# Re-timing the shared-bank task tables of the fused scan, with the routing placement step changed to suit

A Trainium2 kernel in raw Bass, reviewed for correctness before it was run.

## The reference

~~~python
import numpy as np
import jax
import jax.numpy as jnp
def _softmax(x, axis=-1):
    return jax.nn.softmax(x, axis=axis)
def _gelu(x):
    return jax.nn.gelu(x, approximate=True)
def _silu(x):
    return jax.nn.silu(x)
def _sigmoid(x):
    return jax.nn.sigmoid(x)
def _layernorm(x, axis=-1, eps=1e-05):
    m = jnp.mean(x, axis=axis, keepdims=True)
    v = jnp.var(x, axis=axis, keepdims=True)
    return (x - m) / jnp.sqrt(v + eps)
def _scatter_add(tgt, idx, src, axis=0):
    return tgt.at[idx].add(src)
def _segment_sum(src, seg, n):
    return jax.ops.segment_sum(src, seg, n)
kernel_name = 'mk_seq_postln_d1_jaxref_r4_ce2c85'
def setup_inputs(seed: int=0):
    np.random.seed(seed)
    _w = jnp.asarray
    def _L0_attn_setup():
        import jax, jax.numpy as jnp
        import numpy as np
        from jax import lax
        D_MODEL = 256
        D_STATE = 16
        D_CONV = 4
        D_INNER = 2 * D_MODEL
        def _selective_scan(u, dt, A, Bm, Cm):
            dA = jnp.exp(jnp.einsum('bld,dn->bldn', dt, A))
            dB = jnp.einsum('bld,bln->bldn', dt, Bm)
            batch, L, D = u.shape
            N = A.shape[1]
            h0 = jnp.zeros((batch, D, N), dtype=u.dtype)
            def step(h, inp):
                dA_i, dB_i, u_i, C_i = inp
                h = dA_i * h + dB_i * u_i[:, :, None]
                y = jnp.einsum('bdn,bn->bd', h, C_i)
                return (h, y)
            xs = (jnp.moveaxis(dA, 1, 0), jnp.moveaxis(dB, 1, 0), jnp.moveaxis(u, 1, 0), jnp.moveaxis(Cm, 1, 0))
            _, ys = lax.scan(step, h0, xs)
            return jnp.moveaxis(ys, 0, 1)
        key = jax.random.key(seed)
        ks = jax.random.split(key, 8)
        s = 0.02
        x = jax.random.normal(ks[0], (2, 256, D_MODEL), dtype=jnp.float32)
        W_in = jax.random.normal(ks[1], (2 * D_INNER, D_MODEL), dtype=jnp.float32) * s
        W_conv = jax.random.normal(ks[2], (D_INNER, 1, D_CONV), dtype=jnp.float32) * s
        b_conv = jnp.zeros((D_INNER,), dtype=jnp.float32)
        W_dt = jax.random.normal(ks[3], (D_INNER, D_INNER), dtype=jnp.float32) * s
        b_dt = jnp.zeros((D_INNER,), dtype=jnp.float32)
        W_B = jax.random.normal(ks[4], (D_STATE, D_INNER), dtype=jnp.float32) * s
        W_C = jax.random.normal(ks[5], (D_STATE, D_INNER), dtype=jnp.float32) * s
        A_log = jnp.log(jnp.tile(jnp.arange(1, D_STATE + 1, dtype=jnp.float32), (D_INNER, 1)))
        W_out = jax.random.normal(ks[6], (D_MODEL, D_INNER), dtype=jnp.float32) * s
        return {'x': x, 'W_in': W_in, 'W_conv': W_conv, 'b_conv': b_conv, 'W_dt': W_dt, 'b_dt': b_dt, 'W_B': W_B, 'W_C': W_C, 'A_log': A_log, 'W_out': W_out}
    _L0_attn_in = _L0_attn_setup()
    def _L0_ffn_setup():
        import jax, jax.numpy as jnp
        import numpy as np
        H = 256
        E = 32
        I = 128
        TOP_K = 6
        IS = 256
        NORM_MIN = 1e-12
        B, S = (2, 256)
        key = jax.random.key(seed)
        ks = jax.random.split(key, 8)
        sc = 0.02
        return {'hidden_states': jax.random.normal(ks[0], (B, S, H), jnp.float32), 'router_weight': jax.random.normal(ks[1], (E, H), jnp.float32) * sc, 'e_score_bias': jnp.zeros((E,), jnp.float32), 'gate_up_proj': jax.random.normal(ks[2], (E, 2 * I, H), jnp.float32) * sc, 'down_proj': jax.random.normal(ks[3], (E, H, I), jnp.float32) * sc, 'shared_gate_w': jax.random.normal(ks[4], (IS, H), jnp.float32) * sc, 'shared_up_w': jax.random.normal(ks[5], (IS, H), jnp.float32) * sc, 'shared_down_w': jax.random.normal(ks[6], (H, IS), jnp.float32) * sc}
    _L0_ffn_in = _L0_ffn_setup()
    _d = {'L0_attn_x': _L0_attn_in['x'], 'L0_attn_W_in': _L0_attn_in['W_in'], 'L0_attn_W_conv': _L0_attn_in['W_conv'], 'L0_attn_b_conv': _L0_attn_in['b_conv'], 'L0_attn_W_dt': _L0_attn_in['W_dt'], 'L0_attn_b_dt': _L0_attn_in['b_dt'], 'L0_attn_W_B': _L0_attn_in['W_B'], 'L0_attn_W_C': _L0_attn_in['W_C'], 'L0_attn_A_log': _L0_attn_in['A_log'], 'L0_attn_W_out': _L0_attn_in['W_out'], 'L0_ffn_router_weight': _L0_ffn_in['router_weight'], 'L0_ffn_e_score_bias': _L0_ffn_in['e_score_bias'], 'L0_ffn_gate_up_proj': _L0_ffn_in['gate_up_proj'], 'L0_ffn_down_proj': _L0_ffn_in['down_proj'], 'L0_ffn_shared_gate_w': _L0_ffn_in['shared_gate_w'], 'L0_ffn_shared_up_w': _L0_ffn_in['shared_up_w'], 'L0_ffn_shared_down_w': _L0_ffn_in['shared_down_w']}
    _x0 = _d['L0_attn_x']
    _d['L0_attn_x'] = jax.random.normal(jax.random.fold_in(jax.random.key(seed), 1), (1, 4096, 256), dtype=_x0.dtype)
    del _x0
    return _d
def reference(L0_attn_x, L0_attn_W_in, L0_attn_W_conv, L0_attn_b_conv, L0_attn_W_dt, L0_attn_b_dt, L0_attn_W_B, L0_attn_W_C, L0_attn_A_log, L0_attn_W_out, L0_ffn_router_weight, L0_ffn_e_score_bias, L0_ffn_gate_up_proj, L0_ffn_down_proj, L0_ffn_shared_gate_w, L0_ffn_shared_up_w, L0_ffn_shared_down_w):
    def _L0_attn_ref(x, W_in, W_conv, b_conv, W_dt, b_dt, W_B, W_C, A_log, W_out):
        import jax, jax.numpy as jnp
        import numpy as np
        from jax import lax
        D_MODEL = 256
        D_STATE = 16
        D_CONV = 4
        D_INNER = 2 * D_MODEL
        def _selective_scan(u, dt, A, Bm, Cm):
            dA = jnp.exp(jnp.einsum('bld,dn->bldn', dt, A))
            dB = jnp.einsum('bld,bln->bldn', dt, Bm)
            batch, L, D = u.shape
            N = A.shape[1]
            h0 = jnp.zeros((batch, D, N), dtype=u.dtype)
            def step(h, inp):
                dA_i, dB_i, u_i, C_i = inp
                h = dA_i * h + dB_i * u_i[:, :, None]
                y = jnp.einsum('bdn,bn->bd', h, C_i)
                return (h, y)
            xs = (jnp.moveaxis(dA, 1, 0), jnp.moveaxis(dB, 1, 0), jnp.moveaxis(u, 1, 0), jnp.moveaxis(Cm, 1, 0))
            _, ys = lax.scan(step, h0, xs)
            return jnp.moveaxis(ys, 0, 1)
        batch, L, _ = x.shape
        xz = x @ W_in.T
        x_in, z = jnp.split(xz, 2, axis=-1)
        xc = jnp.moveaxis(x_in, 1, 2)
        xc = lax.conv_general_dilated(xc, W_conv, (1,), [(D_CONV - 1, 0)], dimension_numbers=('NCH', 'OIH', 'NCH'), feature_group_count=D_INNER)
        xc = xc + b_conv[None, :, None]
        xc = jax.nn.silu(xc)
        x_conv = jnp.moveaxis(xc, 1, 2)
        dt = jax.nn.softplus(x_conv @ W_dt.T + b_dt)
        Bm = x_conv @ W_B.T
        Cm = x_conv @ W_C.T
        A = -jnp.exp(A_log)
        y = _selective_scan(x_conv, dt, A, Bm, Cm)
        out = y * jax.nn.silu(z)
        return out @ W_out.T
    def _L0_ffn_ref(hidden_states, router_weight, e_score_bias, gate_up_proj, down_proj, shared_gate_w, shared_up_w, shared_down_w):
        import jax, jax.numpy as jnp
        import numpy as np
        H = 256
        E = 32
        I = 128
        TOP_K = 6
        IS = 256
        NORM_MIN = 1e-12
        B, S = (2, 256)
        b, s, h = hidden_states.shape
        x = hidden_states.reshape(-1, h)
        T = x.shape[0]
        shared_out = jax.nn.silu(x @ shared_gate_w.T) * (x @ shared_up_w.T) @ shared_down_w.T
        xf = x.astype(jnp.float32)
        router_logits = xf @ router_weight.T
        routing_weights = jax.nn.softmax(router_logits, axis=-1)
        corrected = routing_weights + e_score_bias
        _, top_idx = jax.lax.top_k(corrected, TOP_K)
        top_w = jnp.take_along_axis(routing_weights, top_idx, axis=-1)
        top_w = top_w / jnp.clip(top_w.sum(axis=-1, keepdims=True), NORM_MIN)
        top_w = top_w.astype(x.dtype)
        combine = jnp.zeros((T, E), x.dtype).at[jnp.arange(T)[:, None], top_idx].add(top_w)
        gu = jnp.einsum('th,eih->tei', x, gate_up_proj)
        gate, up = jnp.split(gu, 2, axis=-1)
        hmid = jax.nn.silu(gate) * up
        y = jnp.einsum('tei,ehi->teh', hmid, down_proj)
        out = jnp.einsum('teh,te->th', y, combine) + shared_out
        return out.reshape(b, s, h)
    x = L0_attn_x
    x = _layernorm(x + _L0_attn_ref(x, L0_attn_W_in, L0_attn_W_conv, L0_attn_b_conv, L0_attn_W_dt, L0_attn_b_dt, L0_attn_W_B, L0_attn_W_C, L0_attn_A_log, L0_attn_W_out), axis=-1)
    x = _layernorm(x + _L0_ffn_ref(x, L0_ffn_router_weight, L0_ffn_e_score_bias, L0_ffn_gate_up_proj, L0_ffn_down_proj, L0_ffn_shared_gate_w, L0_ffn_shared_up_w, L0_ffn_shared_down_w), axis=-1)
    return x
_drawn_inputs = setup_inputs
def setup_inputs(seed=0):
    import zlib
    import numpy as np
    out = dict(_drawn_inputs(seed))
    spreads = {'L0_attn_b_conv': (0.0, 0.8),
     'L0_attn_b_dt': (0.0, 0.8),
     'L0_ffn_e_score_bias': (0.0, 0.8)}
    factors = {'L0_attn_W_in': 8.0,
     'L0_attn_W_conv': 8.0,
     'L0_attn_W_dt': 8.0,
     'L0_attn_W_B': 8.0,
     'L0_attn_W_C': 8.0,
     'L0_attn_A_log': 8.0,
     'L0_attn_W_out': 8.0,
     'L0_ffn_router_weight': 8.0,
     'L0_ffn_gate_up_proj': 8.0,
     'L0_ffn_down_proj': 8.0,
     'L0_ffn_shared_gate_w': 3.378,
     'L0_ffn_shared_up_w': 3.342,
     'L0_ffn_shared_down_w': 3.347}
    for name, (base, spread) in spreads.items():
        noise = np.random.default_rng([zlib.crc32(name.encode()), seed]).standard_normal(out[name].shape)
        drawn = base * np.exp(spread * noise) if base else spread * noise
        out[name] = jnp.asarray(drawn.astype(out[name].dtype))
    for name, factor in factors.items():
        out[name] = (out[name] * factor).astype(out[name].dtype)
    return out
~~~

## The kernel before

This version passed the check below.

Parts that the change does not touch are left out, as marked.

~~~python
from contextlib import ExitStack
import concourse.bass as bass
from concourse import mybir
F32 = mybir.dt.float32
BF16 = mybir.dt.bfloat16
I32 = mybir.dt.int32
U32 = mybir.dt.uint32
ALU = mybir.AluOpType
ACT = mybir.ActivationFunctionType
AX = mybir.AxisListType
P = 128
D = 256
DI = 512
NST = 16
TAPS = 4
L = 4096
CH = 512
NCH = L // CH
KD = D // P
KI = DI // P
TS = CH // P
NT = L // P
E = 32
EI = 128
TOPK = 6
LN_EPS = 1e-5
NEVER, ZAPPED = -3.0e38, -3.2e38
NORM_MIN = 1e-12
CAP = L + P
NTILE = (L * TOPK) // P + E - 1 + 1
BC = 2 * NST
SW = 2 * NST
MH = KI // 2
HD = DI // 2
PE_STEPS = {
    0: [("RX", 0), ("RX", 1)], 1: [("IN", 0), ("IN", 1)], 2: [("IN", 2)], 3: [("IN", 3)],
    4: [("LG", 1), ("Z", 0)], 6: [("Z", 1)], 7: [("Z", 2)], 8: [("Z", 3)],
    9: [("RK", 0)], 10: [("GT", 0), ("GT", 1)],
    11: [("GT", 2), ("GT", 3), ("BC", 0)], 13: [("DT", 0)], 15: [("DT", 1)], 17: [("DT", 2)], 19: [("DT", 3)],
    21: [("OUT", 0)], 23: [("OUT", 1)],
}
LONG = {"BC", "DT"}
AHEAD = {"IN", "BC", "DT"}
BEHIND = {"GT", "OUT"}
LATE = {"RX", "LG", "RK", "PROB", "CHOOSE", "PLACE", "SCATTER"}
ACT_STEPS = {
    1: [("RX", 0), ("RX", 1)], 2: [("IN", 0)], 3: [("IN", 1)], 4: [("IN", 2)], 5: [("IN", 3)],
    6: [("PROB", 0), ("Z", 0)], 7: [("Z", 1)], 8: [("Z", 2)], 9: [("Z", 3), ("TANH", 0)],
    10: [("TANH", 1), ("TANH", 2)], 11: [("TANH", 3), ("GT", 0)], 12: [("GT", 1), ("GT", 2)], 13: [("GT", 3)],
    14: [("BC", 0)], 16: [("DT", 0)], 17: [("ABS", 0)], 18: [("DT", 1), ("EXP", 0)], 19: [("ABS", 1)],
    20: [("DT", 2), ("EXP", 1)], 21: [("ABS", 2)], 22: [("DT", 3), ("EXP", 2)], 23: [("ABS", 3)],
    24: [("EXP", 3)], 25: [("LN", 0)], 26: [("LN", 1)], 27: [("LN", 2)], 28: [("LN", 3)],
}
VE_STEPS = {
    1: [("GATE", 1)], 5: [("LG", 1)],
    6: [("CONV", 0), ("CONV", 1)], 7: [("Z", 0), ("CONV", 2), ("CONV", 3)], 8: [("CHOOSE", 0), ("Z", 1)],
    9: [("Z", 2)], 10: [("PLACE", 0), ("Z", 3)], 11: [("SILU", 0), ("SILU", 1)], 12: [("SILU", 2), ("SILU", 3)],
    15: [("BC", 0)], 17: [("GATE", 0)], 24: [("OUT", 0)], 26: [("OUT", 1), ("STATS", 0)],
    27: [("SOFT", 0)], 28: [("SOFT", 1)], 29: [("SOFT", 2)], 30: [("SOFT", 3), ("NORM", 0)],
}
AFTER = BEHIND | LATE | {"STATS", "NORM", "RSTD"}
POOL_STEPS = {s: [("SCATTER", k) for k in range((s - 11) * TS * TOPK // 21, (s - 10) * TS * TOPK // 21)]
              for s in range(11, SW)}
POOL_STEPS[SW - 3] += [("RSTD", 0)]
AGAIN = 100
MOVED = ("OUT", "STATS", "NORM", "RSTD")
def last_steps(steps, more):
    kept = {s: [u for u in of if u[0] not in MOVED] for s, of in steps.items()}
    return {s: kept.get(s, []) + more.get(s, []) for s in range(SW)}
LAST = {id(steps): last_steps(steps, more) for steps, more in (
    (PE_STEPS, {14: [("OUT", 0)], 15: [("OUT", 1)], 20: [("RX", AGAIN), ("RX", AGAIN + 1)], 22: [("LG", AGAIN + 1)],
                26: [("RK", AGAIN)]}),
    (ACT_STEPS, {21: [("RX", AGAIN), ("RX", AGAIN + 1)], 24: [("PROB", AGAIN)]}),
    (VE_STEPS, {16: [("OUT", 0)], 17: [("OUT", 1), ("STATS", 0)], 19: [("NORM", 0)], 23: [("LG", AGAIN + 1)],
                25: [("CHOOSE", AGAIN)], 27: [("PLACE", AGAIN)]}),
    (POOL_STEPS, {18: [("RSTD", 0)]}),
)}
AHEAD_TOO = AHEAD | {"TANH", "ABS", "EXP", "LN", "CONV", "SILU", "SOFT"}
BEHIND_TOO = BEHIND | {"STATS", "NORM", "RSTD"}
PROLOGUE = [("IN", m) for m in range(KI)] + [("BC", 0)] + [("DT", m) for m in range(KI)]
EPILOGUE = ([("GT", m) for m in range(KI)] + [("OUT", 0), ("OUT", 1)] + [("RX", 0), ("RX", 1), ("LG", 1), ("RK", 0)]
            + [("TOTAL", 1)])
def bank(use):
    return (use[1] + (use[0] == "DT")) % 2
def tasks(steps, s, ahead, behind, late):
    if not ahead:
        steps = LAST[id(steps)]
    return [u for u in steps.get(s, []) if (ahead or u[0] not in AHEAD_TOO) and (behind or u[0] not in BEHIND_TOO)
            and (late or u[0] not in LATE)]
def chunk_of(u, c, par):
    if u[0] in AHEAD_TOO:
        return c + 1, 1 - par
    if u[0] in BEHIND_TOO or (u[0] in LATE and u[1] >= AGAIN):
        return c - 1, 1 - par
    if u[0] in LATE:
        return c - 2, par
    return c, par
def body_uses(b, when):
    return [u for s in range(SW) for u in tasks(PE_STEPS, s, *when) if bank(u) == b]
def px_base(b, c):
    base = len([u for u in PROLOGUE if bank(u) == b])
    if isinstance(c, int) and c < 2:
        return base + (len(body_uses(b, (True, False, False))) if c else 0)
    return (base + len(body_uses(b, (True, False, False))) + len(body_uses(b, (True, True, False)))
            + (c - 2) * len(body_uses(b, (True, True, True))))
def use_no(u, c, when):
    b = bank(u)
    if isinstance(c, str) and c == "prologue":
# ... lines 109 to 113 left out
def transposes_of(u, c, when):
    if u[0] == "OUT":
        return [use_no(("GT", KI - 2 + v), c, when) for v in (0, 1)]
    if u[0] == "LG":
        return [use_no(("RX", u[1] - 1 + v), c, when) for v in (0, 1)]
    return None
def wait(eng, sem, value):
# ... lines 121 to 131 left out
class AfterScan:
    def __init__(self, nc, ctx, A):
        def sb(name, shape, dt=F32):
            return ctx.enter_context(nc.sbuf_tensor(name, shape, dt))
        def sem(name):
            return ctx.enter_context(nc.semaphore(name))
# ... lines 138 to 150 left out
        self.bias = sb("bias", [P, E])
        self.region = sb("region", [P, E])
        self.tri_f = sb("tri_f", [P, P])
        self.tri = sb("tri", [P, P], BF16)
        self.ones = sb("ones", [P, P], BF16)
        self.prob = sb("prob", [P, NT, E])
        self.rank = sb("rank", [P, NT, E])
        self.mask = sb("mask", [P, NT, E], BF16)
        self.masks = sb("masks", [P, E], BF16)
        self.msum = sb("msum", [P, E])
        self.corr = sb("corr", [P, TS, E + 2])
        self.zap = sb("zap", [P, TS, E + 2])
        self.top = sb("top", [P, TS, 8])
        self.rs = sb("rs", [P, TS])
        self.rows_at = sb("rows_at", [P, 2, TS, TOPK], U32)
        self.px = ctx.enter_context(nc.psum_tensor("px", [P, 2, CH], F32))
        self.x1_d = nc.dram_tensor("x1_rows", (L, D), F32, kind="Internal").ap()
        self.rows_d = nc.dram_tensor("expert_rows", (E * CAP, D), F32, kind="Internal").ap()
        self.s_xr = sem("xr_landed")
        self.s_route = sem("routing_constants_landed")
        self.px_full = [sem(f"px_full{i}") for i in range(2)]
        self.px_free = [sem(f"px_free{i}") for i in range(2)]
        self.g_done = sem("g_done")
        self.ln_step = sem("ln_step")
        self.seen = sem("wait_seen")
        self.var_done = sem("var_done")
        self.rstd_done = sem("rstd_done")
# ... lines 178 to 186 left out
    def load_constants(self, sp, A):
        for dst, src in (
            (self.w_r[:], A["router_T"].rearrange("(k p) e -> p k e", p=P)),
            (self.bias[:], A["router_bias"].partition_broadcast(P)),
            (self.region[:], A["region1"].partition_broadcast(P)),
            (self.tri_f[:], A["before"]),
        ):
# ... lines 194 to 198 left out
    def tensor_use(self, pe, u, q, qpar, i, before=None):
# ... lines 200 to 202 left out
        px = self.px
        if kind == "GT" and m == 0:
            pe.wait_ge(self.g_done, 2 * TS * (q + 1))
        if kind == "RX" and m == 0:
            pe.wait_ge(self.x1_done, TS * (q + 1))
        if kind == "OUT" and m == 0 or kind == "LG":
            for v in (0, 1):
                pe.wait_ge(self.px_free[v], before[v] + 1)
        if kind == "RK":
            pe.wait_ge(self.mask_done, q + 1)
        wait(pe, self.px_free[b], i)
        if kind in ("GT", "RX"):
            for t in range(TS):
                src = self.g[:, t, m * P:(m + 1) * P] if kind == "GT" else self.x1[:, qpar, t, m * P:(m + 1) * P]
                mm = pe.transpose(px[:, b, t * P:(t + 1) * P], src, self.ident[:])
        elif kind == "OUT":
            for t in range(2):
                ts = 2 * m + t
                for k in range(KI):
                    mm = pe.matmul(px[:, b, t * D:(t + 1) * D], self.gT[:, k, ts * P:(ts + 1) * P], self.w_out[:, k, :],
                                   start=(k == 0 and t == 0), stop=(k == KI - 1), skip_group_check=True)
        elif kind == "LG":
            pe.wait_ge(self.s_route, 16 * 4)
            for t in range(TS):
                for k in range(KD):
                    mm = pe.matmul(px[:, b, t * E:(t + 1) * E], self.x1T[:, k, t * P:(t + 1) * P], self.w_r[:, k, :],
                                   start=(k == 0 and t == 0), stop=(k == KD - 1), skip_group_check=True)
        elif kind == "RK":
            for t in range(TS):
                terms = [(self.ones, self.masks[:])]
                terms += [(self.ones, self.mask[:, bass.ds(q * TS + v, 1), :]) for v in range(t)]
                terms += [(self.tri, self.mask[:, bass.ds(q * TS + t, 1), :])]
                for n, (lhsT, rhs) in enumerate(terms):
                    mm = pe.matmul(px[:, b, t * E:(t + 1) * E], lhsT[:], rhs, start=(n == 0 and t == 0),
                                   stop=(n == len(terms) - 1), skip_group_check=True)
        else:
            pe.wait_ge(self.rows_ready, q + 1)
            mm = pe.matmul(px[:, b, 0:E], self.ones[:], self.masks[:], start=True, stop=True)
        mm.then_inc(self.px_full[b], 1)
    def scalar_task(self, act, u, q, i):
        kind, m = u
        m = m % AGAIN
        b = bank(u)
        if kind == "PROB":
            act.wait_ge(self.logits_read, q + 1)
            pr = self.prob[:, bass.ds(q * TS, TS), :]
            act.activation(pr, pr, ACT.Exp).then_inc(self.exp_done, 1)
            return
        act.wait_ge(self.px_full[b], i + 1)
        dst = self.gT[:, m, :] if kind == "GT" else self.x1T[:, m, :]
        act.activation(dst, self.px[:, b, :], ACT.Copy).then_inc(self.px_free[b], 1)
    def pool_task(self, pool, u, q, qpar):
        kind, m = u
        m = m % AGAIN
        if kind == "RSTD":
            pool.wait_ge(self.var_done, q + 1)
            pool.tensor_tensor(self.rstd[:], self.var[:], self.half_c[:], ALU.pow).then_inc(self.rstd_done, 1)
        else:
            if m == 0:
                pool.wait_ge(self.rows_ready, q + 1)
                pool.sem_inc(self.seen, 1)
            t, k = m // TOPK, m % TOPK
            pool.indirect_dma_start(self.rows_d, bass.IndirectOffsetOnAxis(self.rows_at[:, qpar, t, k:k + 1], 0),
                                    self.x1[:, qpar, t, :], None).then_inc(self.scattered[qpar], 16)
    ROUTE_STEPS = 15
    def vector_task(self, ve, u, q, qpar, i):
        kind, m = u
        m = m % AGAIN
        b = bank(u)
        x1, xr, mv, stats = self.x1, self.xr, self.mv, self.stats
        here = bass.ds(q * TS, TS)
        prob = self.prob[:, here, :]
        slots, zap, top, rs = self.corr[:, :, 0:E], self.zap[:, :, 0:E], self.top, self.rs
        px3 = self.px[:, b, 0:TS * E].rearrange("p (t e) -> p t e", e=E)
        def then(ins):
            self.n += 1
            ins.then_inc(self.route, 1)
            ve.wait_ge(self.route, self.ROUTE_STEPS * q + self.n)
            ve.sem_inc(self.seen, 1)
        def rows(a):
            return a.unsqueeze(2).to_broadcast([P, TS, E])
        def cols(a):
            return a.unsqueeze(1).to_broadcast([P, TS, E])
        if kind == "OUT":
            ve.wait_ge(self.px_full[b], i + 1)
            ve.wait_ge(self.s_xr, 16 * (q + 1))
            r = xr[:, 2 * m:2 * m + 2, :]
            ve.tensor_tensor(r, self.px[:, b, :].rearrange("p (t d) -> p t d", t=2), r,
                             ALU.add).then_inc(self.px_free[b], 1)
        elif kind == "STATS":
            for v in (0, 1):
                ve.wait_ge(self.px_free[bank(("OUT", v))], i[v] + 1)
            for t in range(TS):
                ve.bn_stats(stats[:, t, :], xr[:, t, :]).then_inc(self.ln_step, 1)
            ve.wait_ge(self.ln_step, 2 * TS * q + TS)
            ve.sem_inc(self.seen, 1)
            for t in range(TS):
                ve.bn_aggr(mv[:, t, :], stats[:, t, :]).then_inc(self.ln_step, 1)
            ve.wait_ge(self.ln_step, 2 * TS * (q + 1))
            ve.tensor_scalar(self.var[:], mv[:, :, 1], LN_EPS, None, ALU.add).then_inc(self.var_done, 1)
        elif kind == "NORM":
            ve.wait_ge(self.rstd_done, q + 1)
            if not (isinstance(q, int) and q < 2):
                ve.wait_ge(self.x1_stored, 16 * (q - 1))
                ve.wait_ge(self.scattered[qpar], (q - qpar) * (8 * TS * TOPK))
            for t in range(TS):
                ve.tensor_scalar(x1[:, qpar, t, :], xr[:, t, :], mv[:, t, 0:1], self.rstd[:, t:t + 1],
                                 ALU.subtract, ALU.mult).then_inc(self.x1_done, 1)
        elif kind == "LG":
            self.n = 0
            ve.wait_ge(self.px_full[b], i + 1)
            then(ve.tensor_reduce(rs[:], px3, AX.X, ALU.max))
            ins = ve.tensor_tensor(prob, px3, rows(rs[:]), ALU.subtract)
            ins.then_inc(self.px_free[b], 1)
            ve.wait_ge(self.px_free[b], i + 1)
            ve.sem_inc(self.logits_read, 1)
        elif kind == "CHOOSE":
            ve.wait_ge(self.exp_done, q + 1)
            ve.sem_inc(self.seen, 1)
            then(ve.tensor_reduce(rs[:], prob, AX.X, ALU.add))
            then(ve.reciprocal(rs[:], rs[:]))
            then(ve.tensor_tensor(prob, prob, rows(rs[:]), ALU.mult))
            then(ve.tensor_tensor(slots, prob, cols(self.bias[:]), ALU.add))
            for t in range(TS):
                last = ve.max(top[:, t, :], self.corr[:, t, 0:E])
            then(last)
            then(ve.memset(top[:, :, TOPK:], NEVER))
            for t in range(TS):
                last = ve.match_replace(self.zap[:, t, :], top[:, t, :], self.corr[:, t, :], ZAPPED)
            then(last)
            ve.tensor_tensor(self.mask[:, here, :], zap, slots, ALU.not_equal).then_inc(self.mask_done, 1)
        elif kind == "PLACE":
            rank, mask = self.rank[:, here, :], self.mask[:, here, :]
            ve.wait_ge(self.px_full[b], i + 1)
            ve.tensor_copy(rank, px3).then_inc(self.px_free[b], 1)
            then(ve.tensor_tensor(zap, px3, cols(self.region[:]), ALU.add))
            then(ve.tensor_tensor(slots, zap, mask, ALU.mult))
            for t in range(TS):
                last = ve.max(top[:, t, :], self.corr[:, t, 0:E])
            then(last)
            if not (isinstance(q, int) and q < 2):
                ve.wait_ge(self.scattered[qpar], (q - qpar) * (8 * TS * TOPK))
            then(ve.tensor_scalar(self.rows_at[:, qpar], top[:, :, 0:TOPK], -1.0, None, ALU.add))
            then(ve.tensor_reduce(self.msum[:], mask.rearrange("p t e -> p e t"), AX.X, ALU.add))
            then(ve.tensor_tensor(self.msum[:], self.msum[:], self.masks[:], ALU.add))
            then(ve.tensor_copy(self.masks[:], self.msum[:]))
            ve.sem_inc(self.rows_ready, 1)
            assert self.n == self.ROUTE_STEPS, self.n
    def vector_constants(self, ve):
        ve.memset(self.half_c[:], -0.5)
        ve.memset(self.ones[:], 1.0)
        ve.memset(self.masks[:], 0.0)
        ve.memset(self.corr[:, :, E:], NEVER)
        ve.wait_ge(self.s_route, 16 * 4)
        ve.tensor_copy(self.tri[:], self.tri_f[:])
def mamba(nc, A, after):
    with ExitStack() as ctx:
        def sb(name, shape, dt=F32):
            return ctx.enter_context(nc.sbuf_tensor(name, shape, dt))
        def sem(name):
            return ctx.enter_context(nc.semaphore(name))
        g, xr, ident, w_out = after.g, after.xr, after.ident, after.w_out
        px, px_full, px_free, g_done = after.px, after.px_full, after.px_free, after.g_done
        w_in = sb("w_in", [P, KD, 2 * DI])
        w_dt = sb("w_dt", [P, KI, DI])
        w_bc = sb("w_bc", [P, KI, 3 * BC])
        w_conv = sb("w_conv", [P, KI, TAPS])
        b_conv = sb("b_conv", [P, KI])
        b_dt = sb("b_dt", [P, KI])
        a_neg = sb("a_neg", [P, KI, NST])
        sel_f = sb("sel_f", [3 * BC, BC])
        sel = sb("sel", [3 * BC, BC], BF16)
        xT = sb("xT", [P, 2, KD, CH])
        xin = sb("xin", [P, KI, TAPS - 1 + CH])
        u_sb = sb("u", [P, KI, CH])
        scr = sb("scr", [P, KI, CH])
        vb = sb("vb", [P, KI, CH])
        dt = sb("dt", [P, 2, KI, CH])
        dtu = sb("dtu", [P, KI, CH])
        dbu = sb("dbu", [P, 2, MH, CH])
        h = sb("h", [P, 2, MH, CH])
# ... lines 384 to 387 left out
        brow = scr[0:NST, 1, :]
        bc3 = sb("bc3", [3 * BC, 2, CH], BF16)
        bcr = scr[0:3 * BC, 0, :]
        b_dram = nc.dram_tensor("b_rows", (2, NST, CH), F32, kind="Internal").ap()
        carry = sb("carry", [P, NST, KI])
        y_ps = ctx.enter_context(nc.psum_tensor("y_ps", [P, TS, HD], F32))
        da_ps = ctx.enter_context(nc.psum_tensor("da_ps", [P, 2, CH], F32))
        cb_ps = ctx.enter_context(nc.psum_tensor("cb_ps", [P, 2, CH], F32))
# ... lines 396 to 422 left out
        NW = 10
        @block.sync
        def _(sp):
# ... lines 426 to 445 left out
            def spread_rows(q, qpar):
# ... lines 447 to 449 left out
                for n in range(NST):
                    wait(sp, dbu_done, SW * q - NST + n + 1)
                    sp.dma_start(bb[:, n, :], b_dram[qpar, n].partition_broadcast(P)).then_inc(bb_landed[n], 16)
            def load_xT(q, qpar):
# ... lines 454 to 476 left out
        def _(pe):
            def part(u, k0, k1, q, qpar, i):
                kind, m = u
                b = bank(u)
                out = px[:, b, :]
                last = k1 == (KD if kind in ("IN", "Z") else KI)
                if k0 == 0:
                    if kind == "IN" and m == 0:
                        pe.wait_ge(s_xT[qpar], (q - qpar) * 8 + 16)
                    if kind == "BC":
                        pe.wait_ge(u_done, KI * (q + 1))
                    wait(pe, px_free[b], i)
                for k in range(k0, k1):
                    if kind == "IN":
                        lhsT, rhs = w_in[:, k, m * P:(m + 1) * P], xT[:, qpar, k, :]
                    elif kind == "Z":
                        lhsT, rhs = xT[:, qpar, k, m * P:(m + 1) * P], w_in[:, k, DI:2 * DI]
                    elif kind == "BC":
                        lhsT, rhs, out = w_bc[:, k, :], u_sb[:, k, :], px[0:3 * BC, b, :]
                    else:
                        lhsT, rhs = w_dt[:, k, m * P:(m + 1) * P], u_sb[:, k, :]
# ... lines 498 to 500 left out
            def spread_c(c, s, par):
                n = s % NST
                if s == 0:
                    pe.wait_ge(bc_step, 3 * (c + 1))
                wait(pe, hc_done, SW * c + s - 1)
                pe.matmul(cb_ps[:, s % 2, :], sel[:, NST + n:NST + n + 1].to_broadcast([3 * BC, P]), bc3[:, par, :],
                          start=True, stop=True).then_inc(cb_full, 1)
            def sum_states(c, s):
                pe.wait_ge(hc_done, SW * c + s + 1)
                if s % NST == 0:
                    wait(pe, g_done, TS * (2 * c + s // NST))
# ... lines 512 to 522 left out
            def body(c, par, when):
                ahead, behind, late = when
                for s in range(SW):
                    if s > 0:
                        sum_states(c, s - 1)
                    elif behind:
                        sum_states(c - 1, SW - 1)
                    if s + 1 < SW:
                        spread_c(c, s + 1, par)
                    elif ahead:
# ... lines 533 to 545 left out
            chunks(pe, body)
            sum_states(NCH - 1, SW - 1)
        @block.scalar
        def _(act):
            def task(u, q, qpar, i, before=None):
                kind, m = u
                b = bank(u)
                if kind in ("IN", "Z", "BC", "DT"):
                    act.wait_ge(px_full[b], i + 1)
                if kind == "IN":
                    if m == 0:
                        act.wait_ge(head_done, q + 1)
                    act.activation(xin[:, m, TAPS - 1:], px[:, b, :], ACT.Copy).then_inc(px_free[b], 1)
                elif kind == "TANH":
                    act.wait_ge(conv_step, KI * TAPS * q + KI * (TAPS - 1) + m + 1)
                    if before is not None:
                        act.wait_ge(px_free[bank(("Z", TS - 1))], before + 1)
                    act.activation(scr[:, m, :], u_sb[:, m, :], ACT.Tanh).then_inc(tanh_u, 1)
                elif kind == "BC":
                    wait(act, brow_stored, 16 * q)
                    act.activation(brow[:], px[0:NST, b, :], ACT.Copy).then_inc(brow_done, 1)
                    act.activation(bc3[:, qpar, :], px[0:3 * BC, b, :], ACT.Copy).then_inc(bc_hi, 1)
                elif kind == "DT":
                    wait(act, dt_done, KI * q)
                    act.activation(vb[:, m, :], px[:, b, :], ACT.Identity, bias=b_dt[:, m:m + 1]).then_inc(px_free[b], 1)
                elif kind == "ABS":
                    act.wait_ge(px_free[bank(("DT", m))], i + 1)
                    act.wait_ge(bc_step, 3 * (q + 1))
                    act.wait_ge(brow_stored, 16 * (q + 1))
                    act.activation(scr[:, m, :], vb[:, m, :], ACT.Abs).then_inc(soft_abs, 1)
                elif kind == "EXP":
                    act.wait_ge(soft_abs, KI * q + m + 1)
                    act.activation(scr[:, m, :], scr[:, m, :], ACT.Exp, scale=-1.0).then_inc(soft_exp, 1)
                elif kind == "LN":
                    act.wait_ge(soft_exp, KI * q + m + 1)
                    act.activation(scr[:, m, :], scr[:, m, :], ACT.Ln, bias=1.0).then_inc(soft_log, 1)
                elif kind == "Z":
                    if m > 0:
                        act.wait_ge(px_free[1 - b], before + 1)
                    act.activation(thz[:], px[:, b, :], ACT.Tanh).then_inc(tanh_z, 1)
            def decay(c, par, s, m):
                n, mt = s % NST, s // NST * MH + m
                if n == 0 and m == 0:
                    act.wait_ge(dt_done, KI * c + mt + MH)
                wait(act, scan_done, (SW * c + s) * MH + m - 1)
                act.activation(da_ps[:, m, :], dt[:, par, mt, :], ACT.Exp,
                               scale=a_neg[:, mt, n:n + 1]).then_inc(da_full, 1)
            def keep_state(c, s):
                n, m0 = s % NST, s // NST * MH
                act.wait_ge(scan_done, (SW * c + s + 1) * MH)
                act.activation(carry[:, n, m0:m0 + MH], h[:, s % 2, :, CH - 1], ACT.Copy).then_inc(carry_done, 1)
            act.wait_ge(s_w, 16 * NW)
            act.activation(a_neg[:], a_neg[:], ACT.Exp).then_inc(prep, 1)
            act.wait_ge(prepv, 4)
            for kind in ("IN", "TANH", "BC", "DT", "ABS", "EXP", "LN"):
                for m in range(1 if kind == "BC" else KI):
                    of = ("DT", m) if kind == "ABS" else (kind, m)
# ... lines 603 to 625 left out
        def _(pool):
            def times_u(q, qpar, half):
                pool.wait_ge(dt_done, KI * q + MH * (half + 1))
                wait(pool, dbu_done, SW * (q - 1) + NST * (half + 1))
                r = slice(MH * half, MH * (half + 1))
                pool.tensor_tensor(dtu[:, r, :], dt[:, qpar, r, :], u_sb[:, r, :], ALU.mult).then_inc(dtu_done, 1)
            def times_b(c, s):
# ... lines 633 to 635 left out
                if half == 0:
                    pool.wait_ge(bb_landed[n], 16 * (c + 1))
                wait(pool, scan_done, MH * (SW * c + s - 1))
                pool.tensor_tensor(dbu[:, s % 2], dtu[:, MH * half:MH * (half + 1), :],
                                   bb[:, n, :].unsqueeze(1).to_broadcast([P, MH, CH]), ALU.mult).then_inc(dbu_done, 1)
# ... lines 641 to 653 left out
        def _(ve):
            def task(u, q, qpar, i):
# ... lines 656 to 659 left out
                elif kind == "SILU":
                    ve.wait_ge(tanh_u, KI * q + m + 1)
                    ve.scalar_tensor_tensor(u_sb[:, m, :], scr[:, m, :], 1.0, u_sb[:, m, :],
                                            ALU.add, ALU.mult).then_inc(u_done, 1)
                elif kind == "BC":
                    bc_parts(q, qpar, b, i)
                elif kind == "SOFT":
                    ve.wait_ge(soft_log, KI * q + m + 1)
                    ve.scalar_tensor_tensor(dt[:, qpar, m, :], vb[:, m, :], 0.0, scr[:, m, :],
                                            ALU.max, ALU.add).then_inc(dt_done, 1)
                elif kind == "GATE":
                    ve.wait_ge(ytr_done, SW * q + NST * (m + 1))
                    for t in range(TS):
                        ve.tensor_tensor(g[:, t, m * HD:(m + 1) * HD], y_ps[:, t, :], zg[:, t, m * HD:(m + 1) * HD],
                                         ALU.mult).then_inc(g_done, 1)
                elif kind == "Z":
                    ve.wait_ge(tanh_z, TS * q + m + 1)
                    ve.scalar_tensor_tensor(zg[:, m, :], thz[:], 1.0, px[:, b, :], ALU.add, ALU.mult).then_inc(px_free[b], 1)
            def conv_tap(q, k, i):
                for m in range(KI):
                    src = xin[:, m, k:k + CH]
                    if k == 0:
                        if m == 0:
                            for v in (2, 3):
                                ve.wait_ge(px_free[bank(("IN", v))], i[v - 2] + 1)
                            wait(ve, dtu_done, 2 * q)
                        ve.tensor_scalar(u_sb[:, m, :], src, w_conv[:, m, 0:1], b_conv[:, m:m + 1],
                                         ALU.mult, ALU.add).then_inc(conv_step, 1)
                    else:
                        ve.wait_ge(conv_step, KI * TAPS * q + KI * (k - 1) + m + 1)
                        ve.scalar_tensor_tensor(u_sb[:, m, :], src, w_conv[:, m, k:k + 1], u_sb[:, m, :],
                                                ALU.mult, ALU.add).then_inc(conv_step, 1)
                if k == TAPS - 1:
                    ve.wait_ge(conv_step, KI * TAPS * (q + 1))
                    ve.tensor_copy(xin[:, :, 0:TAPS - 1], xin[:, :, CH:CH + TAPS - 1]).then_inc(head_done, 1)
            def bc_parts(q, par, b, i):
                lo, lo2 = slice(BC, 2 * BC), slice(2 * BC, 3 * BC)
                ve.wait_ge(bc_hi, q + 1)
                for r in (lo, lo2):
                    last = ve.tensor_tensor(bcr[r], px[r, b, :], bc3[r, par, :], ALU.subtract)
                last.then_inc(px_free[b], 1)
                ve.wait_ge(px_free[b], i + 1)
                for r in (lo, lo2):
                    last = ve.tensor_copy(bc3[r, par, :], bcr[r])
# ... lines 704 to 708 left out
            def scans(c, s):
                n, m0 = s % NST, s // NST * MH
                ve.wait_ge(dbu_done, SW * c + s + 1)
                wait(ve, hc_done, SW * c + s - 1)
                for m in range(MH):
                    ve.wait_ge(da_full, MH * (SW * c + s) + m + 1)
                    ve.tensor_tensor_scan(h[:, s % 2, m, :], da_ps[:, m, :], dbu[:, s % 2, m, :],
                                          carry[:, n, m0 + m:m0 + m + 1], ALU.mult, ALU.add).then_inc(scan_done, 1)
            def times_c(c, s):
                ve.wait_ge(cb_full, SW * c + s + 1)
                ve.wait_ge(scan_done, MH * (SW * c + s + 1))
                ve.tensor_tensor(hc[:, s % 2], h[:, s % 2],
                                 cb_ps[:, s % 2, :].unsqueeze(1).to_broadcast([P, MH, CH]),
# ... lines 722 to 769 left out
GR = 8
def experts(nc, A, out, after):
    LAG = 3
    HALVES = 2
    with ExitStack() as ctx:
        def sb(name, shape, dt=F32):
            return ctx.enter_context(nc.sbuf_tensor(name, shape, dt))
        def sem(name):
            return ctx.enter_context(nc.semaphore(name))
# ... lines 779 to 801 left out
        YR, XR = 8, 4
# ... lines 803 to 814 left out
        ps = ctx.enter_context(nc.psum_tensor("ps", [P, 6, CH], F32))
# ... lines 816 to 819 left out
        res_d = nc.dram_tensor("results", (NTILE * P, D), F32, kind="Internal").ap()
        tab_d = nc.dram_tensor("tile_table", (2, 2 * P), I32, kind="Internal").ap()
# ... lines 822 to 858 left out
        EARLY = 1
# ... lines 860 to 878 left out
        NC = 3
        x1_d, rows_d = after.x1_d, after.rows_d
        @block.sync
        def _(sp):
# ... lines 883 to 916 left out
            for par in range(2):
                sp.wait_ge(after.scattered[par], 16 * TS * TOPK * NCH // 2)
            first_rows = []
            def step(i, r):
# ... lines 921 to 935 left out
        def _(pe):
            for u in EPILOGUE:
                after.tensor_use(pe, u, last_q, last_par, last_use(u), transposes_of(u, "epilogue", None))
            for v in (0, 1):
                pe.wait_ge(after.px_free[v], last_use(("TOTAL", 1) if v else ("RK", 0)) + 1)
            pe.wait_ge(s_c, 16 * NC)
            def shared(c):
# ... lines 943 to 1035 left out
        def _(pool):
# ... lines 1037 to 1050 left out
            for j in range(NT):
                wait(pool, added, TOPK * (j - 1))
                for k in range(TOPK):
                    pool.indirect_dma_start(gb[:, j % 2, k, :], None, res_d,
# ... lines 1055 to 1060 left out
        def _(ve):
# ... lines 1062 to 1067 left out
            def rows(a):
                return a.unsqueeze(2).to_broadcast([P, NT, E])
            def cols(a):
                return a.unsqueeze(1).to_broadcast([P, NT, E])
            ve.memset(zeros[:], 0.0).then_inc(zero_ready, 1)
# ... lines 1073 to 1084 left out
            def add_shared(c):
                ve.wait_ge(dn_full, c + 1)
                ve.tensor_tensor(xall[:, c * TS:(c + 1) * TS, :], xall[:, c * TS:(c + 1) * TS, :], dn_ps[:],
                                 ALU.add).then_inc(dn_added, 1)
            C, N_, INC, EXC = (cnt[:, i, :] for i in range(4))
            ve.wait_ge(after.px_full[1], last_use(("TOTAL", 1)) + 1)
            then(ve.tensor_copy(C, px[:, 1, 0:E]))
            then(ve.tensor_tensor(cnt[:, 4, :], C, after.region[:], ALU.add))
            ve.tensor_scalar(cnt_i[:, 1, :], cnt[:, 4, :], -1.0, None, ALU.add).then_inc(pads_at, 1)
            ve.wait_ge(s_c, 16 * NC)
            then(ve.tensor_scalar(cnt_i[:, 0, :], C, float(P - 1), None, ALU.add))
# ... lines 1096 to 1110 left out
            then(ve.tensor_copy(tab_i[:, 0, :], tab[:, 2, :]))
            ve.tensor_tensor(tab_i[:, 1, :], tab[:, 4, :], tab[:, 5, :], ALU.add).then_inc(tab_ready, 1)
            for c in range(EARLY):
                product(c)
# ... lines 1115 to 1121 left out
            then(last)
            ve.tensor_scalar(results_at[:], top[:, :, 0:TOPK], -1.0, None, ALU.add).then_inc(results_ready, 1)
            then(ve.tensor_tensor(prob[:], prob[:], mask[:], ALU.mult))
            then(ve.tensor_reduce(rs[:], prob[:], AX.X, ALU.add))
# ... lines 1126 to 1164 left out
            for j in range(NT):
# ... lines 1166 to 1169 left out
                if j % TS == 0:
                    ve.wait_ge(dn_added, j // TS + 1)
                ve.wait_ge(gathered[j % 2], 16 * TOPK * (j // 2 + 1))
                for k in range(TOPK):
                    if k > 0:
                        ve.wait_ge(added, TOPK * j + k)
                    ve.scalar_tensor_tensor(xall[:, j, :], gb[:, j % 2, k, :], wk[:, j, k:k + 1], xall[:, j, :],
                                            ALU.mult, ALU.add).then_inc(added, 1)
                ve.wait_ge(added, TOPK * (j + 1))
                ve.bn_stats(stats[:, j, :], xall[:, j, :]).then_inc(ln_step, 1)
                ve.wait_ge(ln_step, 2 * j + 1)
                ve.bn_aggr(mv[:, j, :], stats[:, j, :]).then_inc(ln_step, 1)
                if j % GR == GR - 1:
                    g = slice(j + 1 - GR, j + 1)
                    ve.wait_ge(ln_step, 2 * j + 2)
                    ve.tensor_scalar(var[:, g], mv[:, g, 1], LN_EPS, None, ALU.add).then_inc(var_done, 1)
                if j % GR == 4 and j > GR:
                    normalise(j // GR - 1)
# ... lines 1188 to 1193 left out
def kernel(**inputs):
# ... lines 1195 to 1202 left out
    arrays = {
# ... lines 1204 to 1212 left out
        "ident": np.eye(P, dtype=np.float32), "sel3": np.tile(np.eye(BC, dtype=np.float32), (3, 1)),
# ... lines 1214 to 1216 left out
    A = {k: nc.dram_tensor(k + "_d", v.shape, F32, kind="ExternalInput").ap() for k, v in arrays.items()}
    out = nc.dram_tensor("out_d", (L, D), F32, kind="ExternalOutput").ap()
# ... lines 1219 to 1222 left out
~~~

## The change

The change moves most matmul, activation, vector and scatter tasks about one scan step later, so each engine takes up a unit after its producer has had time to finish it. The order of uses within each of the two `px` banks is kept, so the use numbers computed by `use_no` still hold. `PLACE` now makes both of its reads of the rank bank before returning the bank, and orders the next vector operation by the bank's own semaphore. That saves one step on the route semaphore, so `ROUTE_STEPS` becomes 14.

~~~diff
--- before.py
+++ after.py
@@ -32,36 +32,36 @@
 SW = 2 * NST
 MH = KI // 2
 HD = DI // 2
 PE_STEPS = {
-    0: [("RX", 0), ("RX", 1)], 1: [("IN", 0), ("IN", 1)], 2: [("IN", 2)], 3: [("IN", 3)],
-    4: [("LG", 1), ("Z", 0)], 6: [("Z", 1)], 7: [("Z", 2)], 8: [("Z", 3)],
-    9: [("RK", 0)], 10: [("GT", 0), ("GT", 1)],
-    11: [("GT", 2), ("GT", 3), ("BC", 0)], 13: [("DT", 0)], 15: [("DT", 1)], 17: [("DT", 2)], 19: [("DT", 3)],
-    21: [("OUT", 0)], 23: [("OUT", 1)],
+    0: [("RX", 0), ("RX", 1)], 1: [("IN", 0)], 2: [("IN", 1)], 3: [("IN", 2)], 4: [("IN", 3)],
+    5: [("LG", 1), ("Z", 0)], 6: [("Z", 1)], 7: [("Z", 2)], 8: [("Z", 3)],
+    9: [("RK", 0)], 10: [("GT", 0), ("GT", 1)], 11: [("GT", 2), ("GT", 3)],
+    12: [("BC", 0)], 14: [("DT", 0)], 16: [("DT", 1)], 18: [("DT", 2)], 20: [("DT", 3)],
+    22: [("OUT", 0)], 24: [("OUT", 1)],
 }
 LONG = {"BC", "DT"}
 AHEAD = {"IN", "BC", "DT"}
 BEHIND = {"GT", "OUT"}
 LATE = {"RX", "LG", "RK", "PROB", "CHOOSE", "PLACE", "SCATTER"}
 ACT_STEPS = {
-    1: [("RX", 0), ("RX", 1)], 2: [("IN", 0)], 3: [("IN", 1)], 4: [("IN", 2)], 5: [("IN", 3)],
-    6: [("PROB", 0), ("Z", 0)], 7: [("Z", 1)], 8: [("Z", 2)], 9: [("Z", 3), ("TANH", 0)],
-    10: [("TANH", 1), ("TANH", 2)], 11: [("TANH", 3), ("GT", 0)], 12: [("GT", 1), ("GT", 2)], 13: [("GT", 3)],
-    14: [("BC", 0)], 16: [("DT", 0)], 17: [("ABS", 0)], 18: [("DT", 1), ("EXP", 0)], 19: [("ABS", 1)],
-    20: [("DT", 2), ("EXP", 1)], 21: [("ABS", 2)], 22: [("DT", 3), ("EXP", 2)], 23: [("ABS", 3)],
-    24: [("EXP", 3)], 25: [("LN", 0)], 26: [("LN", 1)], 27: [("LN", 2)], 28: [("LN", 3)],
+    2: [("RX", 0), ("RX", 1)], 3: [("IN", 0)], 4: [("IN", 1)], 5: [("IN", 2)], 6: [("IN", 3)],
+    7: [("Z", 0)], 8: [("PROB", 0), ("Z", 1)], 9: [("Z", 2)], 10: [("Z", 3), ("TANH", 0)],
+    11: [("TANH", 1), ("TANH", 2)], 12: [("TANH", 3), ("GT", 0)], 13: [("GT", 1), ("GT", 2)], 14: [("GT", 3)],
+    15: [("BC", 0)], 17: [("DT", 0)], 18: [("ABS", 0)], 19: [("DT", 1), ("EXP", 0)], 20: [("ABS", 1)],
+    21: [("DT", 2), ("EXP", 1)], 22: [("ABS", 2)], 23: [("DT", 3), ("EXP", 2)], 24: [("ABS", 3)],
+    25: [("EXP", 3)], 26: [("LN", 0), ("LN", 1)], 27: [("LN", 2)], 28: [("LN", 3)],
 }
 VE_STEPS = {
-    1: [("GATE", 1)], 5: [("LG", 1)],
-    6: [("CONV", 0), ("CONV", 1)], 7: [("Z", 0), ("CONV", 2), ("CONV", 3)], 8: [("CHOOSE", 0), ("Z", 1)],
-    9: [("Z", 2)], 10: [("PLACE", 0), ("Z", 3)], 11: [("SILU", 0), ("SILU", 1)], 12: [("SILU", 2), ("SILU", 3)],
-    15: [("BC", 0)], 17: [("GATE", 0)], 24: [("OUT", 0)], 26: [("OUT", 1), ("STATS", 0)],
-    27: [("SOFT", 0)], 28: [("SOFT", 1)], 29: [("SOFT", 2)], 30: [("SOFT", 3), ("NORM", 0)],
+    1: [("GATE", 1)],
+    7: [("LG", 1), ("CONV", 0), ("CONV", 1)], 8: [("Z", 0), ("CONV", 2), ("CONV", 3)], 9: [("CHOOSE", 0), ("Z", 1)],
+    10: [("Z", 2)], 11: [("PLACE", 0), ("Z", 3)], 12: [("SILU", 0), ("SILU", 1)], 13: [("SILU", 2), ("SILU", 3)],
+    16: [("BC", 0)], 18: [("GATE", 0)], 25: [("OUT", 0)], 27: [("OUT", 1), ("STATS", 0)],
+    28: [("SOFT", 0)], 29: [("SOFT", 1), ("SOFT", 2)], 30: [("SOFT", 3), ("NORM", 0)],
 }
 AFTER = BEHIND | LATE | {"STATS", "NORM", "RSTD"}
-POOL_STEPS = {s: [("SCATTER", k) for k in range((s - 11) * TS * TOPK // 21, (s - 10) * TS * TOPK // 21)]
-              for s in range(11, SW)}
+POOL_STEPS = {s: [("SCATTER", k) for k in range((s - 12) * TS * TOPK // 20, (s - 11) * TS * TOPK // 20)]
+              for s in range(12, SW)}
 POOL_STEPS[SW - 3] += [("RSTD", 0)]
 AGAIN = 100
 MOVED = ("OUT", "STATS", "NORM", "RSTD")
 def last_steps(steps, more):
@@ -263,9 +263,9 @@
                 pool.sem_inc(self.seen, 1)
             t, k = m // TOPK, m % TOPK
             pool.indirect_dma_start(self.rows_d, bass.IndirectOffsetOnAxis(self.rows_at[:, qpar, t, k:k + 1], 0),
                                     self.x1[:, qpar, t, :], None).then_inc(self.scattered[qpar], 16)
-    ROUTE_STEPS = 15
+    ROUTE_STEPS = 14
     def vector_task(self, ve, u, q, qpar, i):
         kind, m = u
         m = m % AGAIN
         b = bank(u)
@@ -333,10 +333,12 @@
             ve.tensor_tensor(self.mask[:, here, :], zap, slots, ALU.not_equal).then_inc(self.mask_done, 1)
         elif kind == "PLACE":
             rank, mask = self.rank[:, here, :], self.mask[:, here, :]
             ve.wait_ge(self.px_full[b], i + 1)
-            ve.tensor_copy(rank, px3).then_inc(self.px_free[b], 1)
-            then(ve.tensor_tensor(zap, px3, cols(self.region[:]), ALU.add))
+            ve.tensor_copy(rank, px3)
+            ve.tensor_tensor(zap, px3, cols(self.region[:]), ALU.add).then_inc(self.px_free[b], 1)
+            ve.wait_ge(self.px_free[b], i + 1)
+            ve.sem_inc(self.seen, 1)
             then(ve.tensor_tensor(slots, zap, mask, ALU.mult))
             for t in range(TS):
                 last = ve.max(top[:, t, :], self.corr[:, t, 0:E])
             then(last)
~~~

## The check

The check is the build for the chip, then a run in the instruction-level simulator with its race detector on. The run must end, and the outputs must be finite and agree with the reference within bounds. The ways it can end:

A. it passes
B. a data race: two accesses to the same memory (SBUF, PSUM or DRAM) that nothing orders, a PSUM bank conflict among them
C. a semaphore race: a wait that different increments can meet, or an increment or clear that is not ordered with a wait and can change what the wait sees
D. deadlock or hang: instructions wait on each other for ever, whether the build finds the cycle, the simulator stops, or the run times out
E. NaN or inf turns up in an output or on the way
F. wrong values: finite, but they differ from the reference by more than the check allows
G. a read of memory that was never written or still holds another tile's data, or an access out of bounds
H. the build refuses the kernel: no space, an operand or instruction that the hardware rules do not allow, or a check of the builder such as low-precision accumulation
I. the chip stops the program with an error

## The review, before the run

**Order of bank uses.** `PE_STEPS` lists the same units in the same order: RX0, RX1, IN0–3, LG1, Z0–3, RK0, GT0–3, BC0, DT0–3, OUT0, OUT1. `bank` is unchanged, so every `use_no` and every threshold on `px_full` and `px_free` stands. The two-step BC and DT units still get free following steps (12/13, 14/15, up to 20/21) before OUT0 at 22.

**PLACE.** Two vector operations read `px3`: the copy to `rank`, then the add into `zap`. The increment of `px_free[0]` now sits on the second, so GT0's transpose cannot enter the bank under that read. The old code released after the copy. With PLACE at vector step 11 and GT0 at tensor step 10, that would no longer be acceptable. `ve.wait_ge(self.px_free[b], i + 1)` orders `zap` before `slots`, the pattern LG already uses. No other increment can stand in for it, because the next use of the bank needs this count first. There is still one release per use.

**Route count.** LG has 1 `then`, CHOOSE 7 and PLACE 6 (slots, max, rows_at, two on msum, masks). The total is 14, which matches the constant and the assert.

**Scatter table.** `(s-12)*24//20` to `(s-11)*24//20` for s = 12..31 covers 0..23 once each. Pool starts at 12, one step after PLACE, as before.

**Waits that now reach forward.** PE step s issues `sum_states(s-1)` and `spread_c(s+1)`; its tasks appear to follow them.
- IN0 (PE 1) needs RX0 from ACT 2.
- Z1 (PE 6) needs LG from VE 7. Z2 needs VE 8, Z3 VE 9, RK VE 10, and GT0/GT1 VE 11. VE step s+1 needs at most `cb` of s+1, already issued, so these close.
- RK also needs `mask_done` from VE 9, which needs PROB at ACT 8, which needs LG at VE 7.
- GT3 (PE 11) needs GT1 freed at ACT 13, two steps ahead. ACT 13 should need no more than scan 13. That follows `times_c(11)`, whose `cb` was issued at PE 10. It closes.
- BC0 (PE 12) needs SILU3 at VE 13 and GT2 at ACT 13. OUT0 (PE 22) needs DT3 at ACT 23, the same distance as before.
- TANH3 (ACT 12) waits for Z3 at VE 11, one step back, also the old distance.

**Least trusted place: GATE0, moved from 17 to 18.** `sum_states(c,16)` at PE 17 waits for `g_done >= TS*(2c+1)` before `spread_c(18)`. If the vector body ran `times_c(18)` before the tasks of step 18, the two engines would lock. That body is not shown. The old PLACE read `px3` after releasing the bank and still passed. That is most easily explained if a step's vector tasks run before `times_c(s-1)`, which orders them before PE's tasks of the same step. In that layout, or with tasks between `scans(s)` and `times_c(s)`, GATE0 is safe.

**SOFT1 now at 29.** Pool's `times_u` half 0 waits for it. It would hang only if placed before `times_b(29)`, an unlikely spot.

**Other buffers.**
- `g`: GATE0 waits for `ytr_done`, which follows the previous chunk's GT on the tensor queue.
- `x1T`, `gT`: LG and OUT wait on the `before` releases.
- `scr`: ABS waits for `bc_step` and `brow_stored`; BC on PE waits for `u_done`.
- `u_sb`, `xin`: guarded by `dtu_done` and `head_done`.
- `rows_at`, `x1`: guarded by `scattered` and `x1_stored`.

**Last chunk.** OUT0 at PE 14 needs GT3 at ACT 14. VE 16/17 then lead to RSTD at Pool 18, NORM at VE 19 and RX at PE 20. These are in order.

No shapes, dtypes or arithmetic change.

A 80%, B 5%, C 2%, D 9%, E 0.5%, F 1.5%, G 0.5%, H 1%, I 0.5%.
Forecast: A

## The result

The version passed the check.

## An earlier try

An earlier version of this change failed with a data race:

~~~text
PsumBankConflict: PSUM bank conflict (core 0): PE WRITE(px) and the earlier DVE READ(px) both use PSUM bank 0, partitions 0-31, and nothing orders them: the earlier instruction is DVE instruction #408 and engine PE is only synchronized with DVE instructions through #407. Two engines may not access one 2048-byte PSUM bank within the same 32-partition quadrant at the same time, reads included and whether or not their bytes overlap (here partitions 0-127 on DVE and 0-127 on PE): the bank is one single-ported RAM per partition and the hardware does not arbitrate. On trn2 the NEFF runs to completion and NRT reports TRAINIUM_NC_ERROR_TYPE_PSUM_COLLISION (NRT_EXEC_COMPLETED_WITH_ERR, code 1004), a colliding read can return corrupted data and a colliding Activation or DVE write is mostly dropped; measured for every pairing of a PE write, an Activation read or write and a DVE read or write in one block, clean across quadrants and across banks. Order the two with a semaphore wait, or put them on different banks. (neuron-cc's scheduler fences such pairs, in a pass concourse does not run; Tile serializes the accesses to each PSUM bank.)
[cut]
~~~

From that version to this one:

~~~diff
--- before.py
+++ after.py
@@ -258,19 +258,19 @@
             pool.wait_ge(self.var_done, q + 1)
             pool.tensor_tensor(self.rstd[:], self.var[:], self.half_c[:], ALU.pow).then_inc(self.rstd_done, 1)
         else:
             if m == 0:
                 pool.wait_ge(self.rows_ready, q + 1)
                 pool.sem_inc(self.seen, 1)
             t, k = m // TOPK, m % TOPK
             pool.indirect_dma_start(self.rows_d, bass.IndirectOffsetOnAxis(self.rows_at[:, qpar, t, k:k + 1], 0),
                                     self.x1[:, qpar, t, :], None).then_inc(self.scattered[qpar], 16)
-    ROUTE_STEPS = 15
+    ROUTE_STEPS = 14
     def vector_task(self, ve, u, q, qpar, i):
         kind, m = u
         m = m % AGAIN
         b = bank(u)
         x1, xr, mv, stats = self.x1, self.xr, self.mv, self.stats
         here = bass.ds(q * TS, TS)
         prob = self.prob[:, here, :]
         slots, zap, top, rs = self.corr[:, :, 0:E], self.zap[:, :, 0:E], self.top, self.rs
         px3 = self.px[:, b, 0:TS * E].rearrange("p (t e) -> p t e", e=E)
@@ -328,20 +328,22 @@
             then(last)
             then(ve.memset(top[:, :, TOPK:], NEVER))
             for t in range(TS):
                 last = ve.match_replace(self.zap[:, t, :], top[:, t, :], self.corr[:, t, :], ZAPPED)
             then(last)
             ve.tensor_tensor(self.mask[:, here, :], zap, slots, ALU.not_equal).then_inc(self.mask_done, 1)
         elif kind == "PLACE":
             rank, mask = self.rank[:, here, :], self.mask[:, here, :]
             ve.wait_ge(self.px_full[b], i + 1)
-            ve.tensor_copy(rank, px3).then_inc(self.px_free[b], 1)
-            then(ve.tensor_tensor(zap, px3, cols(self.region[:]), ALU.add))
+            ve.tensor_copy(rank, px3)
+            ve.tensor_tensor(zap, px3, cols(self.region[:]), ALU.add).then_inc(self.px_free[b], 1)
+            ve.wait_ge(self.px_free[b], i + 1)
+            ve.sem_inc(self.seen, 1)
             then(ve.tensor_tensor(slots, zap, mask, ALU.mult))
             for t in range(TS):
                 last = ve.max(top[:, t, :], self.corr[:, t, 0:E])
             then(last)
             if not (isinstance(q, int) and q < 2):
                 ve.wait_ge(self.scattered[qpar], (q - qpar) * (8 * TS * TOPK))
             then(ve.tensor_scalar(self.rows_at[:, qpar], top[:, :, 0:TOPK], -1.0, None, ALU.add))
             then(ve.tensor_reduce(self.msum[:], mask.rearrange("p t e -> p e t"), AX.X, ALU.add))
             then(ve.tensor_tensor(self.msum[:], self.msum[:], self.masks[:], ALU.add))
~~~

## Which parts matter

Each of these was run through the same check:

- the change without its part at lines 36 to 40 (from `0: [("RX", 0), ("RX", 1)], 1: [("IN", 0), ("IN", 1)], 2: [("IN", 2)], `) of the kernel before: passed the check
- the change without its part at lines 47 to 63 (from `1: [("RX", 0), ("RX", 1)], 2: [("IN", 0)], 3: [("IN", 1)], 4: [("IN", `) of the kernel before: deadlocked ("DeadlockException: Deadlock detected! / simulate(): machine quiescent with 25 timeline(s) still parked — deadlock: /   core 0 I-14210: parked on SemWait { wait: SyncWait { sync_type: semaphore, id: 162, ant_name: Some("tanh_z_done"), wait_mode: sem_ge_reg, wait_value: None, wait_reg: Some("SP_tmp_191") }, receive_overhead_ns: 0 }")
- the change without its part at lines 337 to 338 (from `ve.tensor_copy(rank, px3).then_inc(self.px_free[b], 1)`) of the kernel before: was refused by the build ("AssertionError: 15 /   line 767, in _: chunks(ve, body) /   line 128, in chunks: body(2 * i, 0, (True, True, True))")

## Why

**PLACE and bank 0 of `px`.** This is the place the runs decide. With `bank` giving RK0, GT0 and GT2 the same bank, the next tensor write after RK0 in bank 0 is GT0, held by `wait(pe, self.px_free[b], i)`. PLACE reads the bank twice on the vector engine: `ve.tensor_copy(rank, px3)` and the add into `zap`. The release now sits on the add, so GT0 comes after both reads. The copy carries no semaphore of its own. An increment on a later vector instruction covers it, as the detector's words "synchronized with DVE instructions through #407" imply.

The earlier try had the same tables but kept the release on the copy. It failed because PE was ordered only through #407 while #408 still read bank 0. Only PLACE and `ROUTE_STEPS` differ between that try and this version. The copy and the add therefore fit #407 and #408, though the message does not name them.

The old tables passed with the same early release. There PLACE and GT0 were both at step 10; now PLACE is at vector step 11 and GT0 is still at tensor step 10. A likely reason is that `sum_states(c, 9)`, which PE issues before its step-10 tasks, waits on `hc_done`. If `times_c(9)` follows the vector tasks of step 10, that wait would have covered the second read. The vector body is left out, so this is inference. The new PLACE with all the old tables was not run.

**The wait that replaces a `then`.** `slots` reads `zap`, and `ve.wait_ge(self.px_free[b], i + 1)` orders the two. No other increment can supply that count, since the next use of the bank is written only after this release. Leaving the wait out would drop the only semaphore order between writer and reader (not run).

**The route count.** LG calls `then` once, CHOOSE seven times and PLACE now six times, which makes 14. With the old PLACE and `ROUTE_STEPS = 14`, the assertion stopped the build at 15.

**Use numbers.** `use_no` counts the order of units per bank, not their steps, and that order is unchanged. The run with the old `PE_STEPS` entries and everything else new passed. The tensor table's move is therefore not needed for correctness.

**The consumer tables.** The new tensor table with the old scalar, vector and pool tables deadlocked. LG1 has the least slack there. PE at step 5 first issues `sum_states(c, 4)`, which waits for `times_c(4)`, and only then LG1. The old vector table places LG1 at its own step 5, waiting on `px_full[1]`. If those vector tasks come before `times_c(4)` in the vector program, the vector engine waits for PE's LG1 while PE waits for a product queued behind that very task. The new table puts LG at vector step 7.

The evidence does not prove this cycle. The only wait printed is on `tanh_z_done`, with a register named `SP_tmp_191`. It may be a bystander, and most of the sync engine's code is left out.

**GATE0 at vector step 18.** PE at step 17 holds `sum_states(c, 16)` on `wait(pe, g_done, TS * (2 * c + s // NST))` before it issues `spread_c` for scan step 18. Had the vector body needed that spread before its step-18 tasks, the run would have hung. It ended, so the layout allows it.

**Scatters.** The new ranges for steps 12 to 31 cover 0 to 23 once each. They start one step after PLACE, behind `pool.wait_ge(self.rows_ready, q + 1)`.

## On a chip

The pass does not show that the later steps make the kernel faster on a chip; nothing shown measures it. The Trainium skill's PSUM page says a collision there returns wrong data with status 1004 at the end of the run, so the order the race detector accepted has to hold on silicon as well, and no chip run is shown.

## The review in hindsight

The forecast was right. The deciding step was: "The increment of `px_free[0]` now sits on the second, so GT0's transpose cannot enter the bank under that read", with the remark that the old release "would no longer be acceptable" once PLACE stands at vector step 11 and GT0 at tensor step 10. The earlier try failed in just that way. The count of 14 was also worked out; the assertion held with the new `PLACE` and stopped the build at 15 with the old one.

The guess that vector tasks run before `times_c(s-1)` fits both the earlier pass of the old PLACE and the deadlock of the old consumer tables, though no line shown proves it.

One gap did no harm. The list under "Waits that now reach forward" is almost all PE waiting for another engine. It did not go through the consumers' own waits on `px_full`, for instance LG1 at tensor step 5 against vector step 7. The run with the old consumer tables deadlocked, though no line printed shows which wait closed that cycle.

## What to carry to other kernels

When tasks are re-timed across engines, put each buffer's release on the last instruction that reads it, and check that every earlier read, above all one on another engine, is ordered before that release; a release after the first of two reads can pass under one schedule and become a PSUM bank conflict under the next. Check the producer and consumer tables against each other in both directions: producers waiting for a free buffer and consumers waiting for a full one. When a counted step is replaced by another semaphore, recount the per-trip constant and make sure no other increment can satisfy the new wait.
